# A change to a kernel

A Trainium2 kernel in Tile for eight cores. Each change is traced through the code before it is run; then its result is given, and at the end why.

## The inputs

From the reference program:

~~~python
kernel_name = 'mk_flamingo_gated_d1_seqx_r8_f01f62'
~~~

The reference program's inputs, by name, type and shape, before any split over the cores:

~~~text
x: bfloat16 [4, 256, 256]
fside_BxS2xS2_0: bfloat16 [4, 256, 256]
ctx_1024: bfloat16 [4, 256, 128]
g_xattn: bfloat16 [1]
g_ffn: bfloat16 [1]
L0_ffn_expert_wealth: bfloat16 [8]
L0_ffn_conf_W: bfloat16 [8, 256]
L0_ffn_conf_b: bfloat16 [8]
L0_ffn_base_gate: bfloat16 [256, 896]
L0_ffn_base_up: bfloat16 [256, 896]
L0_ffn_base_down: bfloat16 [896, 256]
L0_ffn_gate_A: bfloat16 [8, 256, 64]
L0_ffn_gate_B: bfloat16 [8, 64, 896]
L0_ffn_up_A: bfloat16 [8, 256, 64]
L0_ffn_up_B: bfloat16 [8, 64, 896]
L0_ffn_down_A: bfloat16 [8, 896, 64]
L0_ffn_down_B: bfloat16 [8, 64, 256]
~~~

## The kernel

This version passes the check below.

~~~python
import concourse.bass as bass
import concourse.tile as tile
from concourse import dve_ops, mybir
from concourse.replica_groups import CoreAddress, get_dma_mask_from_physical, logical_to_physical_core_id
F32 = mybir.dt.float32
BF16 = mybir.dt.bfloat16
U32 = mybir.dt.uint32
I8 = mybir.dt.int8
ALU = mybir.AluOpType
ACTF = mybir.ActivationFunctionType
AX = mybir.AxisListType
EPS = 1e-6
LN_EPS = 1e-5
QMAX = 127.0
MAGIC = 12582912.0
SCALING = 0.25
NG = 4
GROUP = [list(range(8))]
FROM = (range(1, 2), range(2, 4), range(4, 8))
def input_shard_spec():
    pair = ("core_a", "core_b")
    return {
        "x": (pair, None, None),
        "fside_BxS2xS2_0": (pair, None, None),
        "ctx_1024": (pair, None, None),
    }
def kernel(tc, ins, outs):
    nc = tc.nc
    with tc.tile_pool(name="sb", bufs=1) as sb, tc.tile_pool(
        name="ps", bufs=1, space=bass.MemoryType.PSUM
    ) as ps:
        got = [sb.tile([128, len(r), 256], BF16, name=f"got{r[0]}") for r in FROM]
        mine = sb.tile([128, 256], BF16, name="mine")
        idf = sb.tile([128, 128], F32, name="idf")
        nc.gpsimd.memset(idf[:], 1.0)
        nc.gpsimd.affine_select(idf[:], idf[:], [[1, 128]], ALU.is_equal, 0.0, base=0, channel_multiplier=-1)
        for g in got:
            nc.gpsimd.memset(g[:].bitcast(F32), 0.0)
        with tc.collective(replica_groups=GROUP, shared_outs=[g[:] for g in got], sems=3) as cc:
            with tc.manual_schedule():
                body(tc, nc, ins, sb, ps, idf, mine)
            to_rank0(tc, cc, got, mine)
        rows = outs[0][:].rearrange("b (h p) d -> p (b h) d", p=128)
        nc.scalar.dma_start(out=rows[:, 0], in_=mine[:])
        for r, g in zip(FROM, got):
            nc.sync.dma_start(out=rows[:, r[0] : r[-1] + 1], in_=g[:])
def to_rank0(tc, cc, got, mine):
    for arm in tc.SwitchCoreId([mybir.EngineType.Pool]):
        chip = arm.logical - arm.logical % 8
        phys = [logical_to_physical_core_id(chip + k, arm.node_id_4) for k in range(8)]
        masks = [get_dma_mask_from_physical(p, phys[0]) for p in phys]
        rank = arm.logical % 8
        if rank == 0:
            cc.wait_entry_barrier(synchronizes=[g[:] for g in got])
            for r, g, sem in zip(FROM, got, cc.sems):
                cc.wait_inc(sem, 2 * sum(masks[k].bit_count() for k in r), acquire=[g[:]])
        else:
            to = CoreAddress.from_physical(phys[0])
            dst, sem = next((g[:, rank - r[0]], sem) for r, g, sem in zip(FROM, got, cc.sems) if rank in r)
            for k in (slice(0, 128), slice(128, 256)):
                cc.remote_dma(dst[:, k], mine[:, k], remote_sem=sem, pid=to.pnc, routing_id=to.rid, dma_engine_mask=masks[rank])
def body(tc, nc, ins, sb, ps, idf, mine):
    V, S, G, T, D = nc.vector, nc.scalar, nc.gpsimd, nc.tensor, nc.sync
    x = ins["x"][0]
    n = [0]
    def t(shape, dt=F32, name=None):
        n[0] += 1
        nm = name or f"t{n[0]}"
        return sb.tile(shape, dt, name=nm, tag=nm)
    nb = [0]
    def bank(shape, dt=F32, tag=None):
        n[0] += 1
        nb[0] += 1
        tag = tag or "b"
        return ps.tile(shape, dt, name=f"p{n[0]}", tag=tag, bufs=NG if tag == "g" else 8 - NG)
    xt = t([128, 2, 256], BF16, "xt")
    for j, eng in enumerate((D, S)):
        eng.dma_start(out=xt[:, j], in_=x[j * 128 : (j + 1) * 128, :])
    wt = t([128, 2, 256], BF16, "wt")
    D.dma_start(out=wt[:], in_=ins["fside_BxS2xS2_0"][0].rearrange("(j p) d -> p j d", p=128))
    dwt = t([128, 2, 128], BF16, "dwt")
    S.dma_start(out=dwt[:], in_=ins["ctx_1024"][0].rearrange("(j p) d -> p j d", p=128))
    S.preload_act_table(ACTF.Sqrt)
    def load(name, shape, src):
        o = t(shape, BF16, name)
        D.dma_start(out=o[:], in_=src)
        return o
    cw = load("cw", [8, 256], ins["L0_ffn_conf_W"][:, :])
    gg = t([128, 2], BF16, "gg")
    D.dma_start(out=gg[:, 0:1], in_=ins["g_xattn"][:].partition_broadcast(128))
    D.dma_start(out=gg[:, 1:2], in_=ins["g_ffn"][:].partition_broadcast(128))
    bg = load("bg", [128, 2, 896], ins["L0_ffn_base_gate"][:].rearrange("(p k) i -> p k i", k=2))
    cb = load("cb", [128, 8], ins["L0_ffn_conf_b"][:].partition_broadcast(128))
    wea = load("wea", [128, 8], ins["L0_ffn_expert_wealth"][:].partition_broadcast(128))
    ga = t([128, 2, 8, 64], BF16, "ga")
    ua = t([128, 2, 8, 64], BF16, "ua")
    for o, nm in ((ga, "L0_ffn_gate_A"), (ua, "L0_ffn_up_A")):
        for k in range(2):
            D.dma_start(out=o[:, k], in_=ins[nm][:].rearrange("e (p k) r -> k p e r", k=2)[k])
    half = D.partition_id() % 2
    xo = load("xo", [128, 256], x[bass.ds(half * 128, 128), :])
    bu = load("bu", [128, 2, 896], ins["L0_ffn_base_up"][:].rearrange("(p k) i -> p k i", k=2))
    gb = load("gb", [128, 4, 896], ins["L0_ffn_gate_B"][:].flatten().rearrange("(j p i) -> p j i", p=128, i=896))
    ub = load("ub", [128, 4, 896], ins["L0_ffn_up_B"][:].flatten().rearrange("(j p i) -> p j i", p=128, i=896))
    da = t([128, 7, 8, 64], BF16, "da")
    for c in range(7):
        D.dma_start(out=da[:, c], in_=ins["L0_ffn_down_A"][:].rearrange("e (p c) r -> c p e r", c=7)[c])
    bd = load("bd", [128, 7, 256], ins["L0_ffn_base_down"][:].rearrange("(p c) h -> p c h", c=7))
    db = load("db", [128, 4, 256], ins["L0_ffn_down_B"][:].flatten().rearrange("(j p h) -> p j h", p=128, h=256))
    wu = t([128, 512], BF16, "wu")
    V.memset(wu[:], 1.0)
    epsc = t([128, 1], F32, "epsc")
    V.memset(epsc[:], LN_EPS)
    vhalf, ghalf = V.partition_id() % 2, G.partition_id() % 2
    ones = t([128, 128], F32, "ones")
    V.memset(ones[:], 1.0)
    idb = t([128, 128], BF16, "idb")
    V.tensor_copy(idb[:], idf[:])
    odd = t([128, 1], F32, "odd")
    V.memset(odd[0:64, :], 0.0)
    V.memset(odd[64:128, :], 1.0)
    primed = []
    def prime():
        g = bank([128, 2, 2, 128], tag="g")
        primed.append(g)
        T.matmul(g[:].rearrange("p c s k -> p (c s k)"), lhsT=wu[:, 0:128], rhs=wu[:], start=True, stop=True)
    def warm(k):
        for _ in range(k):
            T.matmul(primed[-1][:, 0, 0], lhsT=wu[:, 0:128], rhs=wu[:, 0:128], start=False, stop=True, skip_group_check=True)
    def tr(o, i):
        T.transpose(o, i, (idf if i.dtype == F32 else idb)[: i.shape[0], : i.shape[0]])
    def row(o, col):
        T.transpose(o, col.broadcast_to([128, 128]), (idf if col.dtype == F32 else idb)[:])
    def absmax(o, i):
        V.tensor_reduce(o, i, AX.X, ALU.max, apply_absolute_value=True)
    def ln_stats(src, nt):
        st, mv, sd = t([128, nt, 6]), t([128, nt, 2]), t([128, nt])
        for j in range(nt):
            V.bn_stats(st[:, j, :], src[:, j, :])
        for j in range(nt):
            V.bn_aggr(mv[:, j, :], st[:, j, :])
        for j in range(nt):
            S.activation(sd[:, j : j + 1], mv[:, j, 1:2], ACTF.Sqrt, bias=epsc[:])
        return mv, sd
    prime()
    wa = t([128, 2, 256], BF16)
    mv1, rstd1 = ln_stats(xt, 2)
    for j in range(2):
        V.reciprocal(rstd1[:, j : j + 1], rstd1[:, j : j + 1])
    wTp = bank([128, 2, 256], BF16, tag="g")
    warm(15)
    for c in range(2):
        for j in range(2):
            tr(wTp[:, c, j * 128 : (j + 1) * 128], wt[:, j, c * 128 : (c + 1) * 128])
    dcp = bank([128, 272], BF16, tag="g")
    dTp, cwp = dcp[:, 0:256], dcp[:, 256:272].rearrange("p (k e) -> p k e", k=2)
    warm(3)
    for j in range(2):
        tr(dTp[:, j * 128 : (j + 1) * 128], dwt[:, j, :])
    for k in range(2):
        T.transpose(cwp[:, k, :], cw[:, k::2], idb[:8, :8])
    S.activation(wa[:], wt[:], ACTF.Abs)
    da_ = t([128, 2, 128], BF16)
    S.activation(da_[:], dwt[:], ACTF.Abs)
    wT2 = t([128, 256], BF16)
    S.activation(wT2[:], dTp, ACTF.Copy)
    cwT = t([128, 2, 8], F32, "cwT")
    S.activation(cwT[:], cwp, ACTF.Copy)
    aw1, aw2 = t([128, 2]), t([128, 1])
    xn, xna = t([128, 2, 256]), t([128, 2, 256])
    xTp = [bank([128, 256]) for _ in range(2)]
    for j in range(2):
        V.tensor_scalar(xn[:, j, :], xt[:, j, :], mv1[:, j, 0:1], rstd1[:, j : j + 1], ALU.subtract, ALU.mult)
        for c in range(2):
            tr(xTp[c][:, j * 128 : (j + 1) * 128], xn[:, j, c * 128 : (c + 1) * 128])
    absmax(aw1[:], wTp[:])
    S.activation(xna[:, 0, :], xn[:, 0, :], ACTF.Abs)
    wT1 = t([128, 2, 256], BF16)
    S.activation(wT1[:], wTp[:], ACTF.Copy)
    S.activation(xna[:, 1, :], xn[:, 1, :], ACTF.Abs)
    def inv_floor(raw, aw):
        V.tensor_scalar(raw[:], aw[:], EPS, None, ALU.max)
        V.reciprocal(raw[:], raw[:])
    def least(L, raw):
        V.tensor_scalar(L[:], raw[:], EPS, 1e-12, ALU.mult, ALU.max)
    def ratio(o, ax, raw, L):
        V.scalar_tensor_tensor(o, ax, raw, L, ALU.mult, ALU.max)
    raw1, L1 = t([128, 2]), t([128, 2])
    raw2, L2 = t([128, 1]), t([128, 1])
    ax1, r1, inv1, s1 = t([128, 2]), t([128, 2]), t([128, 2]), t([128, 2])
    inv_floor(raw1, aw1)
    absmax(ax1[:, 0:1], xTp[0][:])
    least(L1, raw1)
    absmax(ax1[:, 1:2], xTp[1][:])
    for c in range(2):
        cs = slice(c, c + 1)
        ratio(r1[:, cs], ax1[:, cs], raw1[:, cs], L1[:, cs])
    S.activation(s1[:], r1[:], ACTF.Sqrt)
    xsT, wsT = t([128, 2, 256]), t([128, 2, 256])
    invb, sbk = bank([128, 256]), bank([128, 256])
    xsc, rx1, wsc, rw1 = t([128, 2]), t([128, 2]), t([128, 2]), t([128, 2])
    def row_scale(o, mag, rows):
        V.tensor_tensor_reduce(t([128, mag.shape[-1]])[:], mag, rows, 1.0 / QMAX, EPS / QMAX, ALU.mult, ALU.max, o)
    warm(20)
    absmax(aw2[:], wT2[:])
    V.reciprocal(inv1[:], s1[:])
    for o, col in ((sbk, s1), (invb, inv1)):
        for c in range(2):
            row(o[:, c * 128 : (c + 1) * 128], col[:, c : c + 1])
    for c in range(2):
        cs = slice(c, c + 1)
        S.activation(wsT[:, c, :], wT1[:, c, :], ACTF.Copy, scale=s1[:, cs])
    for c in range(2):
        cs = slice(c, c + 1)
        S.activation(xsT[:, c, :], xTp[c][:], ACTF.Copy, scale=inv1[:, cs])
    S.preload_act_table(ACTF.Silu)
    for j in range(2):
        row_scale(wsc[:, j : j + 1], wa[:, j, :], sbk[:])
    V.reciprocal(rw1[:, 0:1], wsc[:, 0:1])
    row_scale(xsc[:, 0:1], xna[:, 0, :], invb[:])
    V.reciprocal(rw1[:, 1:2], wsc[:, 1:2])
    row_scale(xsc[:, 1:2], xna[:, 1, :], invb[:])
    V.reciprocal(rx1[:, 0:1], xsc[:, 0:1])
    V.reciprocal(rx1[:, 1:2], xsc[:, 1:2])
    def quant(o, v, rows):
        V.custom_op(dve_ops.TENSOR_MUL_SAT, out=o, in0=v, in1=rows, s0=QMAX, s1=-QMAX)
    def rnd(o, v, eng=V):
        eng.tensor_scalar(o, v, MAGIC, MAGIC, ALU.add, ALU.subtract)
    rwb, rxb = ([bank([128, 128]), bank([128, 128], tag="g")] for _ in range(2))
    xsp = bank([128, 256])
    warm(6)
    for b, col in ((rwb, rw1), (rxb, rx1)):
        for j in range(2):
            row(b[j][:], col[:, j : j + 1])
    for j in range(2):
        row(xsp[:, j * 128 : (j + 1) * 128], xsc[:, j : j + 1])
    q8 = [t([128, 2, 128], I8) for _ in range(3)]
    qx1 = t([128, 2, 128])
    xq, wq = [t([128, 2, 128], BF16) for _ in range(2)], [t([128, 2, 128], BF16) for _ in range(2)]
    def half(v, j):
        return v[:, :, j * 128 : (j + 1) * 128]
    def both(r):
        return r[:].unsqueeze(1).broadcast_to([128, 2, 128])
    for j in range(2):
        quant(q8[j][:], half(wsT, j), both(rwb[j]))
        S.activation(wq[j][:], q8[j][:], ACTF.Copy)
    quant(q8[2][:], half(xsT, 0), both(rxb[0]))
    S.activation(xq[0][:], q8[2][:], ACTF.Copy)
    quant(qx1[:], half(xsT, 1), both(rxb[1]))
    rnd(xq[1][:], qx1[:])
    xsb = t([128, 256])
    S.activation(xsb[:], xsp[:], ACTF.Copy)
    hwea = t([128, 8])
    V.tensor_scalar(hwea[:], wea[:], 0.5, None, ALU.mult)
    inv_floor(raw2, aw2)
    least(L2, raw2)
    tg = t([128, 2])
    S.activation(tg[:], gg[:], ACTF.Tanh)
    htg = t([128, 1])
    V.tensor_scalar(htg[:], tg[:, 1:2], 0.5, None, ALU.mult)
    hp = [bank([128, 256]) for _ in range(2)]
    warm(12)
    for j in range(2):
        for m in range(2):
            for c in range(2):
                T.matmul(hp[m][:, j * 128 : (j + 1) * 128], lhsT=wq[m][:, c], rhs=xq[j][:, c], start=(j == 0 and c == 0), stop=(j == 1 and c == 1), skip_group_check=True)
    csp = bank([128, 8])
    for k in range(2):
        T.matmul(csp[:], lhsT=ones[:], rhs=cwT[:, k, :], start=(k == 0), stop=(k == 1))
    gs, us, sg, a = (t([128, 256]) for _ in range(4))
    own = ((slice(0, 128), bass.ds(vhalf * 128, 128)), (slice(128, 256), bass.ds(128 - vhalf * 128, 128)))
    other = bass.ds(128 - ghalf * 128, 128)
    u1 = t([128, 256])
    S.activation(u1[:], hp[1][:], ACTF.Copy, scale=wsc[:, 1:2])
    for k, tok in own:
        V.scalar_tensor_tensor(gs[:, k], hp[0][:, tok], wsc[:, 0:1], xsb[:, tok], ALU.mult, ALU.mult)
        S.activation(sg[:, k], gs[:, k], ACTF.Silu)
    S.preload_act_table(ACTF.Sqrt)
    csum = t([128, 8])
    S.activation(csum[:], csp[:], ACTF.Copy)
    V.tensor_tensor(us[:, 0:128], u1[:, own[0][1]], xsb[:, own[0][1]], ALU.mult)
    G.tensor_tensor(us[:, 128:256], u1[:, other], xsb[:, other], ALU.mult)
    for k, _ in own:
        V.tensor_tensor(a[:, k], sg[:, k], us[:, k], ALU.mult)
    ax2, r2, inv2, s2 = t([128, 1]), t([128, 1]), t([128, 1]), t([128, 1])
    absmax(ax2[:], a[:])
    ratio(r2[:], ax2[:], raw2[:], L2[:])
    S.activation(s2[:], r2[:], ACTF.Sqrt)
    V.reciprocal(inv2[:], s2[:])
    aTp = bank([128, 128])
    warm(18)
    tr(aTp[:], a[:, 0:128])
    warm(14)
    aTa = t([128, 128])
    S.activation(aTa[:], aTp[:], ACTF.Abs)
    asT, dsT = t([128, 128]), t([128, 256])
    inv2b, s2b = bank([128, 128]), bank([128, 128])
    row(s2b[:], s2[:])
    row(inv2b[:], inv2[:])
    S.activation(dsT[:], wT2[:], ACTF.Copy, scale=s2[:])
    S.activation(asT[:], a[:, 0:128], ACTF.Copy, scale=inv2[:])
    asc, ra, dsc, rd = t([128, 1]), t([128, 1]), t([128, 2]), t([128, 2])
    for j in range(2):
        row_scale(dsc[:, j : j + 1], da_[:, j, :], s2b[:])
    V.reciprocal(rd[:, 0:1], dsc[:, 0:1])
    row_scale(asc[:], aTa[:], inv2b[:])
    V.reciprocal(rd[:, 1:2], dsc[:, 1:2])
    V.reciprocal(ra[:], asc[:])
    cs2 = t([128, 1])
    V.tensor_tensor(cs2[:], asc[:], tg[:, 0:1], ALU.mult)
    rab, dsp, rdb = bank([128, 128]), bank([128, 256]), [bank([128, 128]), bank([128, 128], tag="g")]
    warm(6)
    for j in range(2):
        row(rdb[j][:], rd[:, j : j + 1])
    row(rab[:], ra[:])
    for j in range(2):
        row(dsp[:, j * 128 : (j + 1) * 128], dsc[:, j : j + 1])
    d8, aqf = t([128, 256], I8), t([128, 128])
    aq, dq = t([128, 128], BF16), t([128, 256], BF16)
    for j in range(2):
        k = slice(j * 128, (j + 1) * 128)
        quant(d8[:, k], dsT[:, k], rdb[j][:])
        S.activation(dq[:, k], d8[:, k], ACTF.Copy)
    quant(aqf[:], asT[:], rab[:])
    rnd(aq[:], aqf[:])
    dsb = t([128, 256])
    S.activation(dsb[:], dsp[:], ACTF.Copy, scale=cs2[:])
    op = bank([128, 256])
    warm(6)
    T.matmul(op[:], lhsT=aq[:], rhs=dq[:], start=True, stop=True)
    x1 = t([128, 1, 256])
    V.tensor_tensor(x1[:, 0, :], op[:], dsb[:], ALU.mult)
    V.tensor_tensor(x1[:, 0, :], x1[:, 0, :], xo[:], ALU.add)
    for _ in range(NG):
        prime()
    banks = primed[-NG:]
    mv2, rstd2 = ln_stats(x1, 1)
    x1p = bank([128, 2, 128], tag="b")
    for k in range(2):
        tr(x1p[:, k, :], x1[:, 0, k::2])
    warm(8)
    x1T = t([128, 2, 128])
    V.tensor_copy(x1T[:], x1p[:])
    S.preload_act_table(ACTF.Silu)
    cp = bank([128, 8], tag="b")
    for k in range(2):
        T.matmul(cp[:], lhsT=x1T[:, k, :], rhs=cwT[:, k, :], start=(k == 0), stop=(k == 1))
    zb = t([128, 8])
    xn2 = t([128, 256], BF16)
    V.reciprocal(rstd2[:], rstd2[:])
    V.tensor_scalar(xn2[:], x1[:, 0, :], mv2[:, 0, 0:1], rstd2[:], ALU.subtract, ALU.mult)
    V.scalar_tensor_tensor(zb[:], csum[:], mv2[:, 0, 0:1], cp[:], ALU.mult, ALU.subtract, reverse1=True)
    x2p = [bank([128, 128], BF16, tag="b") for _ in range(2)]
    warm(2)
    for k in range(2):
        tr(x2p[k][:], xn2[:, k::2])
    x2T = [t([128, 128], BF16) for _ in range(2)]
    V.tensor_copy(x2T[0][:], x2p[0][:])
    V.scalar_tensor_tensor(zb[:], zb[:], rstd2[:], cb[:], ALU.mult, ALU.add)
    V.tensor_copy(x2T[1][:], x2p[1][:])
    th = t([128, 8])
    S.activation(th[:], zb[:], ACTF.Tanh, scale=0.5)
    bids = t([128, 8])
    V.scalar_tensor_tensor(bids[:], th[:], 1.0, hwea[:], ALU.add, ALU.mult)
    m8, i8, idx = t([128, 8]), t([128, 8], U32), t([128, 2], BF16)
    V.max(m8[:], bids[:])
    V.max_index(i8[:], m8[:], bids[:])
    df, rw, rwb_ = t([128, 2]), t([128, 2]), t([128, 2], BF16)
    V.tensor_copy(idx[:], i8[:, 0:2])
    V.tensor_tensor(df[:, 0:1], m8[:, 0:1], m8[:, 1:2], ALU.subtract)
    V.tensor_tensor(df[:, 1:2], m8[:, 1:2], m8[:, 0:1], ALU.subtract)
    st = [None] * 4
    def zproj(A, zp, js=range(4)):
        for k in range(2):
            for j in js:
                T.matmul(zp[:, j, :], lhsT=A[:, k, 2 * j : 2 * j + 2, :].rearrange("p e r -> p (e r)"), rhs=x2T[k][:], start=(j == 0 and k == 0), stop=(j == 3 and k == 1), skip_group_check=True)
    def zcopy(zp):
        z = t([128, 4, 128], BF16)
        S.activation(z[:], zp[:], ACTF.Copy, scale=SCALING)
        return z
    pairs = [(0, 1), (2, 3), (4, 5), (6,)]
    def stage(p):
        st[p] = bank([128, 2, 2, 128], tag="b")
        for i, c in enumerate(pairs[p]):
            for m, B in enumerate((bg, bu)):
                for k in range(2):
                    T.matmul(st[p][:, i, m], lhsT=B[:, k, c::7], rhs=x2T[k][:], start=(i == 0 and m == 0 and k == 0), stop=(i == len(pairs[p]) - 1 and m == 1 and k == 1), skip_group_check=True)
                yield
    gu, hw, hsum = [[None, None] for _ in pairs], {}, {}
    def seed(p, m):
        b = banks[2 * p + m] if 2 * p + m < NG else bank([128, 2, 2, 128], tag="g")
        k = len(pairs[p])
        S.activation(b[:, 0:k], st[p][:, 0:k, m].unsqueeze(2).broadcast_to([128, k, 2, 128]), ACTF.Copy)
        gu[p][m] = b
    def lora(p, m, i, j):
        B = (gb, ub)[m]
        T.matmul(gu[p][m][:, i], lhsT=B[:, j, pairs[p][i] :: 7], rhs=zm[m][j][:], start=False, stop=(i == len(pairs[p]) - 1 and j == 3), skip_group_check=True)
    def glu(p):
        k = len(pairs[p])
        sl, uw, h = (t([128, k, 2, 128], BF16) for _ in range(3))
        hs = t([128, k, 128], BF16)
        S.activation(sl[:], gu[p][0][:, 0:k], ACTF.Silu)
        V.tensor_tensor(uw[:], gu[p][1][:, 0:k], wB[:].unsqueeze(1).broadcast_to([128, k, 2, 128]), ALU.mult)
        V.tensor_tensor(h[:], uw[:], sl[:], ALU.mult)
        V.tensor_tensor(hs[:], h[:, :, 0, :], h[:, :, 1, :], ALU.add)
        for i, c in enumerate(pairs[p]):
            hw[c] = h[:, i]
            hsum[c] = hs[:, i]
    def experts(p):
        for m in range(2):
            for i in range(len(pairs[p])):
                for j in range(4):
                    lora(p, m, i, j)
        glu(p)
    warm(4)
    zg = bank([128, 4, 128], tag="b")
    zproj(ga, zg)
    z = [zcopy(zg)]
    S.activation(rw[:], df[:], ACTF.Tanh, scale=0.5)
    V.tensor_scalar(rwb_[:], rw[:], 1.0, htg[:], ALU.add, ALU.mult)
    for _ in stage(0):
        pass
    ixp = bank([128, 256], BF16, tag="b")
    zu = bank([128, 4, 128], tag="b")
    zproj(ua, zu, (0, 1))
    for s in range(2):
        row(ixp[:, s * 128 : (s + 1) * 128], idx[:, s : s + 1])
    zproj(ua, zu, (2, 3))
    for _ in stage(1):
        pass
    seed(0, 0)
    seed(0, 1)
    z.append(zcopy(zu))
    ixr = t([128, 256], BF16)
    V.tensor_scalar(ixr[:], ixp[:], odd[:], None, ALU.subtract)
    seed(1, 0)
    seed(1, 1)
    mb = [t([128, 2, 128], BF16) for _ in range(4)]
    zm = [[t([128, 2, 128], BF16) for _ in range(4)] for _ in range(2)]
    G.tensor_scalar(db[:], db[:], SCALING, None, ALU.mult)
    def zmask(m, j):
        V.tensor_tensor(zm[m][j][:], mb[j][:], z[m][:, j, :].unsqueeze(1).broadcast_to([128, 2, 128]), ALU.mult)
    late = [stage(2), stage(3)]
    for j in range(5):
        if j < 4:
            V.tensor_scalar(mb[j][:].rearrange("p s k -> p (s k)"), ixr[:], 2.0 * j, None, ALU.is_equal)
        if j > 0:
            zmask(0, j - 1)
    for j in range(4):
        zmask(1, j)
    for _ in late[0]:
        pass
    for j in range(4):
        for i in range(2):
            lora(0, 0, i, j)
        if j > 1:
            next(late[1], None)
        if j == 1:
            wp = bank([128, 256], BF16, tag="b")
            for s in range(2):
                row(wp[:, s * 128 : (s + 1) * 128], rwb_[:, s : s + 1])
            wB = t([128, 2, 128], BF16)
            S.activation(wB[:], wp[:].rearrange("p (s k) -> p s k", s=2), ACTF.Copy)
    for g in late:
        for _ in g:
            pass
    for j in range(4):
        for i in range(2):
            lora(0, 1, i, j)
    glu(0)
    def down(c, q):
        for j in (2 * q, 2 * q + 1):
            T.matmul(tp[q][:, j % 2, :], lhsT=da[:, c, 2 * j : 2 * j + 2, :].rearrange("p e r -> p (e r)"), rhs=hw[c], start=(c == 0 and j % 2 == 0), stop=(c == 6 and j % 2 == 1), skip_group_check=True)
    def base(c):
        for k in range(2):
            T.matmul(yp[k][:], lhsT=hsum[c], rhs=bd[:, c, k * 128 : (k + 1) * 128], start=(c == 0), stop=False, skip_group_check=True)
    tm, tms = t([128, 4, 2, 128], BF16), [t([128, 128], BF16) for _ in range(3)]
    def tmask(q, eng):
        for j in (2 * q, 2 * q + 1):
            V.tensor_tensor(tm[:, j], tp[q][:, j % 2, :].rearrange("p (s k) -> p s k", s=2), mb[j][:], ALU.mult)
        for j in (2 * q, 2 * q + 1)[: 2 - q]:
            eng.tensor_tensor(tms[j][:], tm[:, j, 0], tm[:, j, 1], ALU.add)
    seed(2, 0)
    seed(2, 1)
    experts(1)
    seed(3, 0)
    seed(3, 1)
    experts(2)
    yp = [bank([128, 128], tag="b") for _ in range(2)]
    tp = [bank([128, 2, 256], tag="b") for _ in range(2)]
    for c in range(2):
        down(c, 0)
        down(c, 1)
    experts(3)
    for c in range(2, 4):
        down(c, 0)
        down(c, 1)
    for c in (4, 5, 6):
        down(c, 0)
    tmask(0, G)
    for c in (4, 5, 6):
        down(c, 1)
    tmask(1, V)
    for c in range(7):
        base(c)
    for k in range(2):
        col = slice(k * 128, (k + 1) * 128)
        for j, rows_ in ((0, tms[0][:]), (1, tms[1][:]), (3, tm[:, 3, 0]), (3, tm[:, 3, 1]), (2, tms[2][:])):
            T.matmul(yp[k][:], lhsT=rows_, rhs=db[:, j, col], start=False, stop=(j == 2), skip_group_check=True)
        V.tensor_tensor(mine[:, col], yp[k][:], x1[:, 0, col], ALU.add)
~~~

## The check

Each version is built for the chip and then run in the instruction-level simulator with its race detector on. The run must end, and the outputs must be finite and agree with the reference within bounds. A version can fail by a data race, a semaphore race, a deadlock, NaN or inf, wrong values, a read of memory that it has not written, or a refusal by the build. The simulator fills memory that was never written with NaN and refuses most reads of bytes that still belong to an earlier tile. Tile gives a tile its slot at its first write; tiles of one tag take their slots in the order in which the code first writes them, while other ready work may be reordered; a deadlock over slots is found when the kernel is built.

## Change 1, to the kernel above

~~~diff
--- before.py
+++ after.py
@@ -145,8 +145,11 @@
     prime()
     wa = t([128, 2, 256], BF16)
     mv1, rstd1 = ln_stats(xt, 2)
+    nm = t([128, 1])
+    V.tensor_scalar(nm[:], mv1[:, 1, 0:1], -1.0, None, ALU.mult)
     for j in range(2):
         V.reciprocal(rstd1[:, j : j + 1], rstd1[:, j : j + 1])
+    S.activation(nm[:], nm[:], ACTF.Copy, scale=rstd1[:, 1:2])
     wTp = bank([128, 2, 256], BF16, tag="g")
     warm(15)
     for c in range(2):
@@ -159,21 +162,23 @@
         tr(dTp[:, j * 128 : (j + 1) * 128], dwt[:, j, :])
     for k in range(2):
         T.transpose(cwp[:, k, :], cw[:, k::2], idb[:8, :8])
-    S.activation(wa[:], wt[:], ACTF.Abs)
-    da_ = t([128, 2, 128], BF16)
-    S.activation(da_[:], dwt[:], ACTF.Abs)
-    wT2 = t([128, 256], BF16)
-    S.activation(wT2[:], dTp, ACTF.Copy)
-    cwT = t([128, 2, 8], F32, "cwT")
-    S.activation(cwT[:], cwp, ACTF.Copy)
     aw1, aw2 = t([128, 2]), t([128, 1])
     xn, xna = t([128, 2, 256]), t([128, 2, 256])
     xTp = [bank([128, 256]) for _ in range(2)]
-    for j in range(2):
-        V.tensor_scalar(xn[:, j, :], xt[:, j, :], mv1[:, j, 0:1], rstd1[:, j : j + 1], ALU.subtract, ALU.mult)
+    V.tensor_scalar(xn[:, 0, :], xt[:, 0, :], mv1[:, 0, 0:1], rstd1[:, 0:1], ALU.subtract, ALU.mult)
+    S.activation(xn[:, 1, :], xt[:, 1, :], ACTF.Identity, bias=nm[:], scale=rstd1[:, 1:2])
+    for j in range(2):
         for c in range(2):
             tr(xTp[c][:, j * 128 : (j + 1) * 128], xn[:, j, c * 128 : (c + 1) * 128])
     absmax(aw1[:], wTp[:])
+    da_ = t([128, 2, 128], BF16)
+    for j in range(2):
+        G.tensor_scalar(wa[:, j], wt[:, j], 0.0, None, ALU.abs_max)
+    S.activation(da_[:], dwt[:], ACTF.Abs)
+    cwT = t([128, 2, 8], F32, "cwT")
+    S.activation(cwT[:], cwp, ACTF.Copy)
+    wT2 = t([128, 256], BF16)
+    S.activation(wT2[:], dTp, ACTF.Copy)
     S.activation(xna[:, 0, :], xn[:, 0, :], ACTF.Abs)
     wT1 = t([128, 2, 256], BF16)
     S.activation(wT1[:], wTp[:], ACTF.Copy)
@@ -196,6 +201,7 @@
         cs = slice(c, c + 1)
         ratio(r1[:, cs], ax1[:, cs], raw1[:, cs], L1[:, cs])
     S.activation(s1[:], r1[:], ACTF.Sqrt)
+    S.preload_act_table(ACTF.Silu)
     xsT, wsT = t([128, 2, 256]), t([128, 2, 256])
     invb, sbk = bank([128, 256]), bank([128, 256])
     xsc, rx1, wsc, rw1 = t([128, 2]), t([128, 2]), t([128, 2]), t([128, 2])
@@ -213,7 +219,6 @@
     for c in range(2):
         cs = slice(c, c + 1)
         S.activation(xsT[:, c, :], xTp[c][:], ACTF.Copy, scale=inv1[:, cs])
-    S.preload_act_table(ACTF.Silu)
     for j in range(2):
         row_scale(wsc[:, j : j + 1], wa[:, j, :], sbk[:])
     V.reciprocal(rw1[:, 0:1], wsc[:, 0:1])
~~~

### Trace

1. The diff, in order.
- Hunk 1a adds `nm`, [128,1] fp32 in SBUF, written on VectorE as −mean of row tile 1.
- Hunk 1b adds an in-place ScalarE Copy on `nm` with `scale=rstd1[:, 1:2]`.
- Hunk 2a moves the writers of `da_`, `wT2` and `cwT` below `absmax(aw1...)`, with `cwT` now before `wT2`.
- Hunk 2b unrolls the `xn` loop: half 0 stays on VectorE, half 1 goes to ScalarE `Identity`. The transposes into `xTp` keep their own loop.
- Hunk 2c moves `wa` from one ScalarE Abs to two GpSimd `abs_max` instructions.
- Hunks 3 and 4 move `preload_act_table(ACTF.Silu)` up to just after `s1`.

2. The value of half 1. `nm` first holds −mean (`mv1[:, 1, 0:1]` times −1.0). `rstd1[:, 1:2]` holds sqrt(var+eps) until the loop trip j=1 runs `V.reciprocal`. Does the Copy take the value from before the reciprocal? It is written after both reciprocals, so its traced producer is the second one, giving nm = −mean·rstd. The Trainium skill's ScalarE page states that ACTIVATE computes func(scale·in + bias), so `Identity` yields x·rstd − mean·rstd. This equals the old (x − mean)·rstd except for rounding. An fp32 difference of a few ulp can flip a rare int8 rounding, and no more.

3. Legality of the new ScalarE operands. The scale and bias are [128,1] fp32 in SBUF, and the input is bf16 [128,256]. A Copy with a column scale has the same form as `S.activation(wsT[:, c, :], ..., ACTF.Copy, scale=s1[:, cs])`; its bias is immediate. The in-place Copy reads and writes one element per partition, so no element is overwritten before it is read.

4. Table state. Sqrt was preloaded. `Identity`, `Abs` and `Copy` then run before `s1`. The skill's ScalarE page lists copy, identity and abs as fillers in every set. After `s1` comes the Silu load. The next ScalarE work is `wsT` and `xsT`, four Copies, then `wq` Copies, Tanh, and Silu. Is any Sqrt left between the new and old load places? Only Copies stand there. The next Sqrt is `s2`, which still has its own preload.

5. Names and first readers of the moved tiles. `wT2` is first read by `absmax(aw2[:], wT2[:])`, after `s1` in the text. `cwT` is first read by the `csp` matmuls; `da_` by `row_scale(dsc...)`; `wa` by `row_scale(wsc...)`. All come after the moved writers. `nm` was earlier a loop variable over the strings in `for o, nm in (...)`, and that loop has ended; the `nm` inside `t` is local. Tile names come from the counter `n`, so the extra `t` only renumbers them.

6. Cross-engine order, for a cycle.
- VectorE: stats, `nm`, two reciprocals, `xn` half 0, `aw1`, floors, `ax1`.
- ScalarE: two Sqrts, `nm`, `xn` half 1, `da_`, `cwT`, `wT2`, `xna` 0, `wT1`, `xna` 1, `s1`.
- TensorE: `wTp`, `dTp`, `cwp`, four `xn` transposes.

ScalarE `nm` waits on VectorE reciprocal 2, which waits on ScalarE's Sqrts, which are earlier. The half-1 transposes wait on `Identity`, which waits only on `nm` and `xt`. `cwT` and `wT2` wait on transposes that stand before the `xn` transposes on TensorE. Every arrow points back in the text.

7. PSUM slots. Tag "g" has 4: prime, `wTp`, `dcp`, `rwb[1]`; `rxb[1]` is the fifth. Prime is held by later `warm` calls, so the freed slot is from `wTp` or `dcp`. Their last readers are `aw1` and `wT1`, or `cwT` and `wT2`; all are written before the `rwb` rows. Tag "b": `xTp` twice, `invb`, `sbk` make 4, as before; `xTp` readers are `absmax` and `xsT`, neither changed in relation to the rows. The four transposes keep their order: (j=0,c=0), (0,1), (1,0), (1,1).

8. GpSimd `abs_max`. Trip j=0 covers `wt[:, 0]`, [128,256]; trip 1 covers `wt[:, 1]`; together all 512 columns of `wa`. max(|w|,|0|) = |w|, exact in bf16. Both operands are SBUF, so the no-PSUM rule is met. Each Q7 core reads only its own partitions, whose bytes came from DMA. Does the engine accept this ALU op? The Trainium skill does not say; the passing `G.tensor_scalar(db...)` shows the instruction form, though with mult.

9. Weighing. No fault follows from a printed line. The riskiest access is ScalarE's read of `rstd1[:, 1:2]` into `nm`, closed by the reciprocal loop written above it; the remaining doubt is the builder's acceptance of `abs_max` on GpSimd. The forecast is a pass.

Verdict before the run: it passes the check (chance of passing: 84 in 100).

### Result

The version was refused by the build.

~~~text
AssertionError: tensor_scalar on nc.gpsimd: op0=abs_max and op1=bypass must each be one of bypass, add, subtract, mult, max, min, is_equal, is_gt, is_ge, is_le, is_lt, the Pool engine's TENSOR_SCALAR op set (neuron-cc: NCC_IXCG966 "Instruction engine check failed (Pool)"; a bit-vector op pair is a Vector-engine-only form there, NCC_IBIR766). not_equal and the bit-vector ops run on nc.vector.tensor_scalar; divide, pow, mod and abs_max on neither engine's tensor_scalar
~~~

## Trying a fix

Step 8 raised whether GpSimd takes this op and left it open. The message answers: `tensor_scalar` on `nc.gpsimd` got `op0=abs_max` and `op1=bypass`. `bypass` is in the Pool set and `abs_max` is not. The line is `G.tensor_scalar(wa[:, j], wt[:, j], 0.0, None, ALU.abs_max)`, from hunk 2c, so the build stops at its first trip. The message also bars `abs_max` from `nc.vector.tensor_scalar`, so a move to `V` would be refused as well. The repair has to supply |w| in bf16 on GpSimd from allowed operations: `mult` by -1.0 into `wa`, then the larger of `wt` and `wa`. This keeps the work off ScalarE, as the change intends. The other GpSimd `tensor_scalar`, on `db`, uses `mult`; no other printed line uses `abs_max`.

~~~diff
--- before.py
+++ after.py
@@ -174,5 +174,6 @@
     da_ = t([128, 2, 128], BF16)
     for j in range(2):
-        G.tensor_scalar(wa[:, j], wt[:, j], 0.0, None, ALU.abs_max)
+        G.tensor_scalar(wa[:, j], wt[:, j], -1.0, None, ALU.mult)
+        G.tensor_tensor(wa[:, j], wt[:, j], wa[:, j], ALU.max)
     S.activation(da_[:], dwt[:], ACTF.Abs)
     cwT = t([128, 2, 8], F32, "cwT")
~~~

Negation is exact in bf16, and max(w, -w) is |w|, so `wa` keeps its old values. The second instruction reads `wa` in place, element on element, in the partitions that the same core wrote, and Tile tracks the dependence. No tile or bank is added. The new risk is `ALU.max` in a GpSimd `tensor_tensor`, whose printed uses are `mult` and `add`; the refusal may also have hidden a fault in the ScalarE lines. A pass is likely. Chance of passing: 86 in 100.

The patched version was refused by the build.

~~~text
AssertionError: tensor_tensor on nc.gpsimd: max with in0 dt.bfloat16, in1 dt.bfloat16 and out dt.bfloat16 has no Pool-engine datapath: with a floating-point out the Pool engine runs only pow, or add, subtract and mult on floating-point inputs (neuron-cc: NCC_IBIR766 "the Pool engine only supports pow/add/subtract/mult for float TensorTensor", or NCC_IXCG966 / NCC_IXCG083 when in0 is a 32- or 64-bit integer); use nc.vector.tensor_tensor
~~~

### A second try, on top of the first

The first cause was right: the refusal of `abs_max` is gone. The first patch fell short, because it took the list for `tensor_scalar` as good for `tensor_tensor` too. The new message names `max` with `in0`, `in1` and `out` all `dt.bfloat16`, which is the added line `G.tensor_tensor(wa[:, j], wt[:, j], wa[:, j], ALU.max)`. With a floating-point output, that instruction on GpSimd runs only `pow`, `add`, `subtract` and `mult`. The repair has to keep `max` inside `tensor_scalar`, whose set holds it, and combine the two tensors by an allowed operation. 2·max(w, 0) − w gives 2w − w = w for positive w and 0 − w = −w for negative w, hence |w|. The other GpSimd `tensor_tensor` uses are `mult` for `us` and `add` for `tms`.

~~~diff
--- before.py
+++ after.py
@@ -174,6 +174,6 @@
     da_ = t([128, 2, 128], BF16)
     for j in range(2):
-        G.tensor_scalar(wa[:, j], wt[:, j], -1.0, None, ALU.mult)
-        G.tensor_tensor(wa[:, j], wt[:, j], wa[:, j], ALU.max)
+        G.tensor_scalar(wa[:, j], wt[:, j], 0.0, 2.0, ALU.max, ALU.mult)
+        G.tensor_tensor(wa[:, j], wa[:, j], wt[:, j], ALU.subtract)
     S.activation(da_[:], dwt[:], ACTF.Abs)
     cwT = t([128, 2, 8], F32, "cwT")
~~~

Both operations of the `tensor_scalar` are in the first message's set, and `subtract` on floating-point inputs is in the second's. Doubling is exact in bf16 and the subtraction returns w or −w exactly, so `wa` holds |w|. The in-place read stays element on element, and no tile, bank or PSUM access is added. What remains is a fault hidden behind the build refusals, such as in the moved ScalarE work; that risk is small. Chance of passing: 91 in 100.

The patched version passed the check.

The run confirms that the build takes `max` with `mult` in the `tensor_scalar` and `subtract` in the `tensor_tensor`, and that the outputs stay within bounds; the patched version was not run on a chip. The patch cures the fault for the check. It keeps |w| on GpSimd and the rest of the change, and gives up the single instruction per half: there are now two, the second waiting on the first. The code shows no other place to mend.

## Why change 1 failed

The op set of the engine that receives an instruction decides the case, and it is stated by the build's own assertions. It differs by instruction: GpSimd's `tensor_scalar` takes a maximum, while its `tensor_tensor` with a floating-point output does not. Before the change, `S.activation(wa[:], wt[:], ACTF.Abs)` formed |w| on ScalarE, where absolute value is an activation function and no ALU op is asked for.

On a chip. The build refuses this version, so no program exists and nothing reaches a chip.

The trace in hindsight. Step 8 failed. It reached the right line and asked "Does the engine accept this ALU op?", then left the question open and leaned on `G.tensor_scalar(db...)`, which uses `ALU.mult`. That line shows the instruction form is legal with mult and shows nothing about abs_max.

The kernel's other uses offered a hint: its absolute values come from ScalarE's `ACTF.Abs` or from `apply_absolute_value=True` in `absmax`, and its `tensor_scalar` ops are add, subtract, mult, max and is_equal. abs_max was a new op with no passing use on any engine. Anyone who knows the Pool op set could decide from the line alone.

The first try made a like step from one form to another: it carried `max` from the set of `tensor_scalar` over to `tensor_tensor`, though its forecast named that risk.

Step 9 is false where it says that no fault follows from a printed line: the `abs_max` line is itself the fault. It named the doubt over abs_max last yet called the read of `rstd1[:, 1:2]` the riskiest access. The patched version keeps `nm`, the `Identity` half and the earlier Silu preload, and it passed. Step 6 leaves out one operand: `Identity` does not wait only on `nm` and `xt`, since it also reads `rstd1[:, 1:2]`. That column comes from the reciprocal that `nm` already waits for, so the order found there stands.

To carry over. When a change moves an elementwise op to GpSimd, check each ALU op against the Pool set of that very instruction: a passing call with a different op shows only the instruction form, and an op allowed in `tensor_scalar`, such as max, can be refused in a floating-point `tensor_tensor`. Absolute value by abs_max is accepted in `tensor_scalar` on neither VectorE nor GpSimd; 2·max(w, 0) − w gives it on GpSimd from allowed ops.
